# A change to a kernel

A Trainium2 kernel in Tile for eight cores. Each change is traced through the code before it is run; then its result is given, and at the end why.

## The inputs

From the reference program:

~~~python
kernel_name = 'mk_decoder_postln_d1_seqx_r4_33bc7c'
~~~

The reference program's inputs, by name, type and shape, before any split over the cores:

~~~text
x: bfloat16 [16, 256, 256]
ctx_2048: bfloat16 [16, 77, 512]
L0_attn_Wqkv: bfloat16 [256, 768]
L0_attn_Wproj: bfloat16 [256, 256]
L0_attn_bproj: bfloat16 [256]
L0_xattn_w_qkv: bfloat16 [768, 256]
L0_xattn_w_proj: bfloat16 [256, 256]
L0_xattn_b_proj: bfloat16 [256]
L0_ffn_router_w: bfloat16 [8, 256]
L0_ffn_router_b: bfloat16 [8]
L0_ffn_gate_w: bfloat16 [8, 1024, 256]
L0_ffn_up_w: bfloat16 [8, 1024, 256]
L0_ffn_down_w: bfloat16 [8, 256, 1024]
~~~

## The kernel

This version passes the check below.

~~~python
import contextlib
import concourse.bass as bass
import concourse.tile as tile
from concourse import mybir
from concourse.libnrt import PhysicalAddress, get_dma_mask_from_physical, logical_to_physical_core_id
FP32 = mybir.dt.float32
BF16 = mybir.dt.bfloat16
U32 = mybir.dt.uint32
AF = mybir.ActivationFunctionType
ALU = mybir.AluOpType
AX = mybir.AxisListType
B = 2
N = 256
C = 256
H = 16
D = 16
NC = 77
T = 4
E = 8
F = 1024
CAP = 96
MAIN = 64
REM = 32
EPS = 1e-5
NEG = -1e30
GROUPS = [list(range(8))]
def input_shard_spec():
    all8 = ("core_a", "core_b", "hbm")
    return {
        "x": (all8, None, None),
        "ctx_2048": (all8, None, None),
        "L0_ffn_gate_w": (all8, None, None),
        "L0_ffn_up_w": (all8, None, None),
        "L0_ffn_down_w": (all8, None, None),
    }
def first_bits(mask, n):
    out = 0
    for _ in range(n):
        low = mask & -mask
        assert low, "too few engines"
        out |= low
        mask ^= low
    return out
def bc(ap, pos, n):
    v = ap.unsqueeze(pos)
    shape = list(v.shape)
    shape[pos] = n
    return v.to_broadcast(shape)
def kernel(tc, ins, outs):
    nc = tc.nc
    ins = {k: v[tuple(slice(None) for _ in v.shape)] for k, v in ins.items()}
    x, ctx = ins["x"], ins["ctx_2048"]
    out = outs[0][:, :, :]
    wqkv, wproj, bproj = ins["L0_attn_Wqkv"], ins["L0_attn_Wproj"], ins["L0_attn_bproj"]
    wqkv2, wproj2, bproj2 = ins["L0_xattn_w_qkv"], ins["L0_xattn_w_proj"], ins["L0_xattn_b_proj"]
    rw, rb = ins["L0_ffn_router_w"], ins["L0_ffn_router_b"]
    gw, uw, dw = ins["L0_ffn_gate_w"], ins["L0_ffn_up_w"], ins["L0_ffn_down_w"]
    with contextlib.ExitStack() as ctxs, tc.sbuf_pool(name="sb", bufs=1) as sb, tc.psum_pool(name="ps", bufs=1) as ps, \
         tc.manual_schedule(engines={mybir.EngineType.PE, mybir.EngineType.Activation}):
        def tl(name, shape, dt=BF16, tag=None, bufs=1):
            return sb.tile(shape, dt, name=name, tag=tag or name, bufs=bufs)
        def bank(tag, shape, dt=FP32):
            return ps.tile(shape, dt, name=tag, tag=tag, bufs={"sc": 2, "av": 2, "m": 2}[tag])
        queue = []
        now = [0]
        def later(n, fn):
            queue.append((now[0] + n, len(queue), fn))
        def tick():
            now[0] += 1
            while True:
                due = [q for q in queue if q[0] <= now[0]]
                if not due:
                    return
                q = min(due, key=lambda q: q[:2])
                queue.remove(q)
                q[2]()
        def flush():
            while queue:
                tick()
        x_sb = [tl(f"x_sb{b}", [128, 2, C]) for b in range(B)]
        w_qkv = tl("w_qkv", [128, 2, 768])
        nc.sync.dma_start(x_sb[0][:], x[0].rearrange("(u p) c -> p u c", p=128))
        nc.scalar.dma_start(w_qkv[:], wqkv.rearrange("(k p) c -> p k c", p=128))
        nc.sync.dma_start(x_sb[1][:], x[1].rearrange("(u p) c -> p u c", p=128))
        raw = tl("raw", [128, 6144])
        gw_n = raw[:, 0:2048].rearrange("p (k c) -> p k c", c=C)
        uw_n = raw[:, 2048:4096].rearrange("p (k c) -> p k c", c=C)
        dw_n = raw[:, 4096:6144].rearrange("p (k c) -> p k c", c=F)
        nc.sync.dma_start(gw_n, gw.rearrange("e (k p) c -> p (e k) c", p=128))
        nc.scalar.dma_start(uw_n, uw.rearrange("e (k p) c -> p (e k) c", p=128))
        nc.sync.dma_start(dw_n, dw.rearrange("e (k p) c -> p (e k) c", p=128))
        w_proj = tl("w_proj", [128, 2, C])
        nc.scalar.dma_start(w_proj[:], wproj.rearrange("(k p) c -> p k c", p=128))
        bp_bc = tl("bp_bc", [128, C])
        nc.sync.dma_start(bp_bc[:], bproj.partition_broadcast(128))
        w2_n = tl("w2_n", [128, 6, C])
        nc.sync.dma_start(w2_n[:], wqkv2.rearrange("(k p) c -> p k c", p=128))
        ctx_sb = tl("ctx_sb", [NC, B, 512])
        nc.sync.dma_start(ctx_sb[:], ctx.rearrange("b m c -> m b c"))
        wp2_n = tl("wp2_n", [128, 2, C])
        nc.sync.dma_start(wp2_n[:], wproj2.rearrange("(k p) c -> p k c", p=128))
        bp2_bc = tl("bp2_bc", [128, C])
        nc.sync.dma_start(bp2_bc[:], bproj2.partition_broadcast(128))
        rw_n = tl("rw_n", [E, C])
        nc.sync.dma_start(rw_n[:], rw)
        rb_n = tl("rb_n", [1, E])
        nc.sync.dma_start(rb_n[:], rb.unsqueeze(0))
        ones = tl("ones", [128, 128])
        nc.vector.memset(ones[:], 1.0)
        warm = bank("av", [128, 512])
        for _ in range(20):
            nc.tensor.matmul(warm[:, 0:128], ones[:], ones[:], start=True, stop=True)
        ident = tl("ident", [128, 128])
        nc.gpsimd.affine_select(out=ident[:], in_=ones[:], pattern=[[-1, 128]], compare_op=ALU.is_equal,
                                fill=0.0, base=0, channel_multiplier=1)
        hmask = tl("hmask", [128, 8, 64])
        nc.gpsimd.memset(hmask[:], 1.0)
        nc.gpsimd.affine_select(out=hmask[:], in_=hmask[:], pattern=[[-16, 8], [0, 64]], compare_op=ALU.is_ge,
                                fill=0.0, base=0, channel_multiplier=1)
        nc.gpsimd.affine_select(out=hmask[:], in_=hmask[:], pattern=[[16, 8], [0, 64]], compare_op=ALU.is_ge,
                                fill=0.0, base=15, channel_multiplier=-1)
        identf = tl("identf", [128, 128], FP32)
        nc.gpsimd.tensor_copy(identf[:], ident[:])
        onesf = tl("onesf", [1, 128], FP32)
        nc.gpsimd.memset(onesf[:], 1.0)
        rb_f = tl("rb_f", [1, E], FP32)
        nc.gpsimd.tensor_copy(rb_f[:], rb_n[:])
        neghalf = tl("neghalf", [128, 1], FP32)
        nc.gpsimd.memset(neghalf[:], -0.5)
        KS = [0, 56, 120, 176]
        band = tl("band", [80, 4, 64])
        nc.gpsimd.memset(band[:], 0.0)
        for j in range(4):
            off = KS[j] - 64 * j
            nc.gpsimd.affine_select(out=band[:, j, :], in_=band[:, j, :], pattern=[[1, 64]], compare_op=ALU.is_ge,
                                    fill=NEG, base=8 - off, channel_multiplier=-1)
            nc.gpsimd.affine_select(out=band[:, j, :], in_=band[:, j, :], pattern=[[-1, 64]], compare_op=ALU.is_ge,
                                    fill=NEG, base=8 + off, channel_multiplier=1)
        v1 = [tl(f"v1{b}", [80, 4, H, 17]) for b in range(B)]
        v2 = [tl(f"v2{b}", [128, 2, H, 17]) for b in range(B)]
        ve = tl("ve", [NC, B, H, 17])
        for t_ in (v1[0], v1[1], v2[0], v2[1], ve):
            nc.gpsimd.memset(t_[:].rearrange("p a h e -> p (a h) e")[:, :, 16:17], 1.0)
        upper = tl("upper", [128, 128])
        nc.gpsimd.affine_select(out=upper[:], in_=ones[:], pattern=[[1, 128]], compare_op=ALU.is_gt,
                                fill=0.0, base=0, channel_multiplier=-1)
        iota_e = tl("iota_e", [128, E], FP32)
        nc.gpsimd.iota(iota_e[:], pattern=[[1, E]], base=0, channel_multiplier=0, allow_small_or_imprecise_dtypes=True)
        iota_s = tl("iota_s", [128, CAP])
        nc.gpsimd.iota(iota_s[:], pattern=[[1, CAP]], base=1, channel_multiplier=0, allow_small_or_imprecise_dtypes=True)
        x1b = [tl(f"x1b{b}", [128, 2, C], FP32) for b in range(B)]
        x1h = [tl(f"x1h{b}", [128, 2, C]) for b in range(B)]
        x2h = [tl(f"x2h{b}", [128, 2, C]) for b in range(B)]
        x2l = [tl(f"x2l{b}", [128, 2, C]) for b in range(B)]
        w_gu = tl("w_gu", [128, E, 4096])
        w_dn = tl("w_dn", [128, E, 2048])
        w_mine = tl("w_mine", [128, 6144])
        w2T = tl("w2T", [128, 2, 768])
        wp2T = tl("wp2T", [128, 2, C])
        rwT = tl("rwT", [128, 2, E], FP32)
        keT = tl("keT", [128, 2, B, NC])
        def ln_stats(src):
            st = tl("st", [128, 6], FP32, bufs=4)
            nc.vector.bn_stats(st[:], src)
            mv = tl("mv", [128, 2], FP32, bufs=4)
            nc.vector.bn_aggr(mv[:], st[:])
            rs = tl("rs", [128, 1], FP32, bufs=4)
            nc.vector.tensor_scalar_add(rs[:], mv[:, 1:2], EPS)
            nc.gpsimd.tensor_tensor(rs[:], rs[:], neghalf[:], op=ALU.pow)
            return mv[:, 0:1], rs[:]
        def normalise(eng, dst, src, mr):
            eng.tensor_scalar(dst, src, mr[0], mr[1], op0=ALU.subtract, op1=ALU.mult)
        def broadcast(dst, src):
            with tc.collective(replica_groups=GROUPS, shared_outs=[dst], sems=1) as cc:
                (recv,) = cc.sems
                inc = cc.remote_dma_broadcast_einops(dst, src, remote_sem=recv, repeat="R p f -> S p R f")
                cc.wait_inc(recv, inc, acquire=[dst])
        def to_rank0(cc, sem, dst, src):
            for arm in tc.SwitchCoreId([mybir.EngineType.Pool]):
                rank = arm.logical % 8
                root = logical_to_physical_core_id(arm.logical - rank, arm.node_id_4)
                pa = PhysicalAddress.from_phys(root, node_id=arm.node_id_4)
                mask = first_bits(get_dma_mask_from_physical(int(arm) % 128, root), 8)
                cc.remote_dma(dst[:, rank], src, remote_sem=sem, pid=pa.pnc, routing_id=pa.rid, dma_engine_mask=mask)
                if rank == 0:
                    cc.wait_inc(sem, 64, acquire=[dst])
        def weights():
            for wi, wn in enumerate((gw_n, uw_n)):
                for k in range(2):
                    pt = bank("m", [128, 1024], BF16)
                    for f in range(8):
                        nc.tensor.transpose(pt[:, f * 128:(f + 1) * 128], wn[:, f, k * 128:(k + 1) * 128], ident[:])
                    dst = w_mine[:, wi * 2048 + k * 1024: wi * 2048 + (k + 1) * 1024]
                    (nc.scalar.copy if k else nc.vector.tensor_copy)(dst, pt[:])
                    yield
            broadcast(w_gu[:], w_mine[:, 0:4096])
            for g in range(2):
                pt = bank("m", [128, 1024], BF16)
                for f4 in range(4):
                    f = g * 4 + f4
                    for k in range(2):
                        nc.tensor.transpose(pt[:, f4 * 256 + k * 128: f4 * 256 + (k + 1) * 128],
                                            dw_n[:, k, f * 128:(f + 1) * 128], ident[:])
                dst = w_mine[:, 4096 + g * 1024: 4096 + (g + 1) * 1024]
                (nc.scalar.copy if g else nc.vector.tensor_copy)(dst, pt[:])
                yield
            broadcast(w_dn[:], w_mine[:, 4096:6144])
            yield
        def setup2():
            for b in range(B):
                nc.gpsimd.tensor_copy(ve[:, b, :, 0:16], ctx_sb[:, b, 256:512].rearrange("m (h d) -> m h d", d=16))
            for k in range(2):
                pt = bank("m", [128, 1024], BF16)
                for m in range(6):
                    nc.tensor.transpose(pt[:, m * 128:(m + 1) * 128], w2_n[:, m, k * 128:(k + 1) * 128], ident[:])
                nc.vector.tensor_copy(w2T[:, k, :], pt[:, 0:768])
                yield
            pt = bank("m", [128, 1024], BF16)
            for k in range(2):
                for m in range(2):
                    nc.tensor.transpose(pt[:, k * 256 + m * 128:k * 256 + (m + 1) * 128], wp2_n[:, m, k * 128:(k + 1) * 128], ident[:])
                nc.tensor.transpose(pt[:, 512 + k * 8:512 + k * 8 + 8], rw_n[:, k * 128:(k + 1) * 128], ident[0:E, 0:E])
            nc.vector.tensor_copy(wp2T[:].rearrange("p k c -> p (k c)"), pt[:, 0:512])
            nc.vector.tensor_copy(rwT[:].rearrange("p k c -> p (k c)"), pt[:, 512:528])
            yield
            pt = bank("m", [128, 1024], BF16)
            for a in range(2):
                for b in range(B):
                    o = (a * 2 + b) * 128
                    nc.tensor.transpose(pt[:, o:o + NC], ctx_sb[:, b, a * 128:(a + 1) * 128], ident[0:NC, 0:NC])
            ptv = pt[:, 0:512].rearrange("p (a b m) -> p a b m", a=2, b=2)[:, :, :, 0:NC]
            nc.vector.tensor_copy(keT[:], ptv)
            yield
        def to_T(src):
            xT = tl("xT", [128, 2, 256], bufs=2)
            pt = bank("m", [128, 2, 2, 128], BF16)
            for k in range(2):
                for u in range(2):
                    nc.tensor.transpose(pt[:, k, u, :], src[:, u, k * 128:(k + 1) * 128], ident[:])
            nc.vector.tensor_copy(xT[:], pt[:].rearrange("p k u t -> p k (u t)"))
            return xT
        def project_q(xT, w, b):
            q = tl("q", [128, 2, 256])
            pq = bank("m", [128, 2, 256])
            for a in range(2):
                for k in range(2):
                    nc.tensor.matmul(pq[:, a, :], w[:, k, a * 128:(a + 1) * 128], xT[:, k, :], start=k == 0, stop=k == 1)
            nc.scalar.copy(q[:], pq[:])
            qm_t = tl("qm", [128, 6144], tag="raw") if b else tl("qm", [128, 4096])
            qm = qm_t[:, 0:4096].rearrange("p (a h q) -> p a h q", a=2, h=8)
            for a in range(2):
                nc.vector.tensor_mul(qm[:, a].rearrange("p h (r q) -> p h r q", r=4),
                                     bc(q[:, a, :].rearrange("p (r q) -> p r q", r=4), 1, 8), bc(hmask[:], 2, 4))
            return qm
        def project_k(xT, w):
            kT = tl("kT", [128, 2, 256], bufs=2)
            pq = bank("m", [128, 2, 256])
            for a in range(2):
                for k in range(2):
                    nc.tensor.matmul(pq[:, a, :], w[:, k, 256 + a * 128:256 + (a + 1) * 128], xT[:, k, :], start=k == 0, stop=k == 1)
            nc.scalar.copy(kT[:], pq[:])
            return kT
        def attn_tail(av, w, resid, done):
            avv = av[:, 0:H * 17].rearrange("p (h e) -> p h e", e=17)
            rc = tl("rc", [128, H], FP32, bufs=4)
            nc.vector.reciprocal(rc[:], avv[:, :, 16])
            ao = tl("ao", [128, H, 16], bufs=2)
            nc.vector.tensor_mul(ao[:], avv[:, :, 0:16], bc(rc[:], 2, 16))
            def step2():
                pt = bank("m", [128, 2, 128], BF16)
                for k in range(2):
                    nc.tensor.transpose(pt[:, k, :], ao[:].rearrange("p h d -> p (h d)")[:, k * 128:(k + 1) * 128], ident[:])
                aoT = tl("aoT", [128, 2, 128], bufs=2)
                (nc.vector.tensor_copy if w is wp2T else nc.scalar.copy)(aoT[:], pt[:])
                def step3():
                    pp = bank("m", [128, C])
                    for k in range(2):
                        nc.tensor.matmul(pp[:], aoT[:, k, :], w[:, k, :], start=k == 0, stop=k == 1)
                    y = tl("y", [128, C], FP32, bufs=2)
                    nc.vector.tensor_add(y[:], pp[:], resid)
                    done(y, ln_stats(y[:]))
                later(1, step3)
            later(1, step2)
        def p1_proj(b, st):
            for u in range(2):
                nc.gpsimd.tensor_add(x1b[b][:, u, :], x_sb[b][:, u, :], bp_bc[:])
            xT = to_T(x_sb[b])
            yield
            st["q"] = project_q(xT, w_qkv, b)
            yield
            st["k"] = project_k(xT, w_qkv)
            yield
            for jp in range(2):
                pv = bank("m", [128, 2, 256])
                for j2 in range(2):
                    c0 = KS[jp * 2 + j2]
                    for k in range(2):
                        nc.tensor.matmul(pv[0:80, j2, :], xT[:, k, c0:c0 + 80], w_qkv[:, k, 512:768], start=k == 0, stop=k == 1)
                (nc.vector.tensor_copy if jp else nc.scalar.copy)(
                    v1[b][:, 2 * jp:2 * jp + 2, :, 0:16], pv[0:80].rearrange("p j (h d) -> p j h d", d=16))
                yield
        def p1_attn(b, st):
            qT, kT = st["q"], st["k"]
            for jp in range(2):
                cell = {}
                for blk in range(2):
                    sc = bank("sc", [128, 2, 8, 64])
                    for j2 in range(2):
                        j = jp * 2 + j2
                        nc.tensor.matmul(sc[0:80, j2], kT[:, blk, KS[j]:KS[j] + 80], qT[:, blk, :, 64 * j:64 * j + 64],
                                         start=True, stop=False)
                        nc.tensor.matmul(sc[0:80, j2], ident[0:80, 0:80], bc(band[:, j, :], 1, 8), start=False, stop=True)
                    pT = tl("pT", [128, 1024], bufs=3)
                    pv = pT[0:80].rearrange("p (j h q) -> p j h q", j=2, h=8)
                    nc.scalar.activation(pv, sc[0:80], AF.Exp, scale=0.25)
                    def do_av(blk=blk, pv=pv, jp=jp, cell=cell):
                        if blk == 0:
                            cell["av"] = bank("av", [128, 512])
                        av = cell["av"]
                        for h8 in range(8):
                            h = blk * 8 + h8
                            for j2 in range(2):
                                nc.tensor.matmul(av[64 * j2:64 * j2 + 64, h * 17:(h + 1) * 17], pv[:, j2, h8, :],
                                                 v1[b][:, jp * 2 + j2, h, :], start=True, stop=True, tile_position=(0, 64 * j2))
                        if blk == 1:
                            def done(y, mr, u=jp):
                                normalise(nc.vector, x1h[b][:, u, :], y[:], mr)
                                normalise(nc.vector, x1b[b][:, u, :], y[:], mr)
                                nc.gpsimd.tensor_add(x1b[b][:, u, :], x1b[b][:, u, :], bp2_bc[:])
                            attn_tail(av, w_proj, x1b[b][:, jp, :], done)
                    later(2, do_av)
                    tick()
                    yield
        def p2_proj(b, st):
            x1T = to_T(x1h[b])
            yield
            st["q"] = project_q(x1T, w2T, b)
            yield
            st["k"] = project_k(x1T, w2T)
            yield
            pv = bank("m", [128, 2, 256])
            for u in range(2):
                for k in range(2):
                    nc.tensor.matmul(pv[:, u, :], x1T[:, k, u * 128:(u + 1) * 128], w2T[:, k, 512:768], start=k == 0, stop=k == 1)
            nc.vector.tensor_copy(v2[b][:, :, :, 0:16], pv[:].rearrange("p u (h d) -> p u h d", d=16))
            yield
        def p2_attn(b, st):
            qT, kT = st["q"], st["k"]
            cell = {}
            first = [True, True]
            for kb in range(3):
                kp = NC if kb == 0 else 128
                for blk in range(2):
                    for hh in range(2):
                        sc = bank("sc", [128, 4, 256])
                        lhs = keT[:, blk, b, :] if kb == 0 else kT[:, blk, (kb - 1) * 128:kb * 128]
                        for h2 in range(2):
                            h0 = hh * 4 + h2 * 2
                            nc.tensor.matmul(sc[0:kp, 2 * h2:2 * h2 + 2, :], lhs, qT[:, blk, h0:h0 + 2, :], start=True, stop=True)
                        pT = tl("pT", [128, 1024], bufs=3)
                        nc.scalar.activation(pT[0:kp], sc[0:kp].rearrange("p h q -> p (h q)"), AF.Exp, scale=0.25)
                        def do_av(kb=kb, kp=kp, blk=blk, hh=hh, pT=pT):
                            if not cell:
                                cell["av"] = [bank("av", [128, 512]) for _ in range(2)]
                            for h4 in range(4):
                                h = blk * 8 + hh * 4 + h4
                                vv = ve[:, b, h, :] if kb == 0 else v2[b][:, kb - 1, h, :]
                                for u in range(2):
                                    o = h4 * 256 + u * 128
                                    nc.tensor.matmul(cell["av"][u][:, h * 17:(h + 1) * 17], pT[0:kp, o:o + 128], vv,
                                                     start=first[u], stop=kb == 2, skip_group_check=True)
                                    first[u] = False
                            if kb == 2 and blk == 1 and hh == 1:
                                for u in range(2):
                                    def done(y, mr, u=u):
                                        x2f = tl("x2f", [128, C], FP32, bufs=2)
                                        st["x2f", u] = x2f
                                        normalise(nc.vector, x2f[:], y[:], mr)
                                        nc.gpsimd.tensor_copy(x2h[b][:, u, :], x2f[:])
                                        nc.gpsimd.tensor_sub(x2l[b][:, u, :], x2f[:], x2h[b][:, u, :])
                                    attn_tail(cell["av"][u], wp2T, x1b[b][:, u, :], done)
                        later(2, do_av)
                        tick()
                        yield
        def route(b, st):
            pt = bank("m", [128, 2, 2, 128])
            for u in range(2):
                for k in range(2):
                    nc.tensor.transpose(pt[:, u, k, :], s2[b]["x2f", u][:, k * 128:(k + 1) * 128], identf[:])
            x2T = tl("x2T", [128, 2, 2, 128], FP32)
            (nc.scalar.copy if b else nc.vector.tensor_copy)(x2T[:], pt[:])
            yield
            lgp = bank("m", [128, 2, E])
            for u in range(2):
                nc.tensor.matmul(lgp[:, u, :], onesf[0:1, :], rb_f[:], start=True, stop=False)
                for k in range(2):
                    nc.tensor.matmul(lgp[:, u, :], x2T[:, u, k, :], rwT[:, k, :], start=False, stop=k == 1)
            m8 = tl("m8", [128, 2, 8], FP32)
            i8 = tl("i8", [128, 2, 8], U32)
            for u in range(2):
                nc.vector.max(m8[:, u, :], lgp[:, u, :])
                nc.vector.max_index(i8[:, u, :], m8[:, u, :], lgp[:, u, :])
            oh = tl("oh", [128, 2, 2, E], FP32)
            nc.vector.tensor_tensor(oh[:], bc(bc(iota_e[:], 1, 2), 1, 2), bc(i8[:, :, 0:2], 3, E), op=ALU.is_equal)
            oh1, oh2 = oh[:, :, 0, :], oh[:, :, 1, :]
            A = tl("A", [128, 2, E])
            nc.vector.tensor_add(A[:], oh1, oh2)
            yield
            pos = bank("m", [128, 2, E])
            nc.tensor.matmul(pos[:], upper[:], A[:], start=True, stop=False, skip_group_check=True)
            nc.tensor.matmul(pos[:, 1, :], ones[:], A[:, 0, :], start=False, stop=True, skip_group_check=True)
            posm = tl("posm", [128, 2, E])
            nc.vector.scalar_tensor_tensor(posm[:], pos[:], 1.0, A[:], op0=ALU.add, op1=ALU.mult)
            P_t = tl("P_t", [128, 2, 768], tag="w_qkv")
            Pm = P_t[:, :, 0:512].rearrange("p u (e s) -> p u e s", e=E)
            Pr = P_t[:, :, 512:768].rearrange("p u (e s) -> p u e s", e=E)
            for u in range(2):
                nc.vector.tensor_tensor(Pm[:, u], bc(iota_s[:, 0:MAIN], 1, E), bc(posm[:, u, :], 2, MAIN), op=ALU.is_equal)
                nc.vector.tensor_tensor(Pr[:, u], bc(iota_s[:, MAIN:CAP], 1, E), bc(posm[:, u, :], 2, REM), op=ALU.is_equal)
            d = tl("d", [128, 2], FP32)
            nc.gpsimd.tensor_sub(d[:], m8[:, :, 0], m8[:, :, 1])
            th = tl("th", [128, 2], FP32)
            nc.scalar.activation(th[:], d[:], AF.Tanh, scale=0.5)
            gate = tl("gate", [128, 2, E], FP32)
            nc.gpsimd.tensor_sub(gate[:], oh1, oh2)
            nc.gpsimd.tensor_mul(gate[:], gate[:], bc(th[:], 2, E))
            nc.gpsimd.tensor_add(gate[:], gate[:], A[:])
            gateb = tl("gateb", [128, 2, E])
            nc.gpsimd.tensor_scalar_mul(gateb[:], gate[:], 0.5)
            G_t = tl("G_t", [128, 6, C], tag="w2_n")
            G_v = G_t[:].rearrange("p a c -> p (a c)").rearrange("p (u f) -> p u f", u=2)
            Gm = G_v[:, :, 0:512].rearrange("p u (e s) -> p u e s", e=E)
            Gr = G_v[:, :, 512:768].rearrange("p u (e s) -> p u e s", e=E)
            for u in range(2):
                nc.gpsimd.tensor_mul(Gm[:, u], Pm[:, u], bc(gateb[:, u, :], 2, MAIN))
                nc.gpsimd.tensor_mul(Gr[:, u], Pr[:, u], bc(gateb[:, u, :], 2, REM))
            st["G"] = Gm, Gr
            yield
            xg = tl("xg", [128, 2, E, CAP], bufs=2)
            st["xg"] = xg
            for P, n, s0 in ((Pm, MAIN, 0), (Pr, REM, MAIN)):
                for k in range(2):
                    px = bank("m", [128, E, n])
                    for u in range(2):
                        nc.tensor.matmul(px[:], x2h[b][:, u, k * 128:(k + 1) * 128], P[:, u].rearrange("p e s -> p (e s)"),
                                         start=u == 0, stop=u == 1)
                    (nc.vector.tensor_copy if k else nc.scalar.copy)(xg[:, k, :, s0:s0 + n], px[:])
                    yield
        def weights_T(b, st):
            Gm, Gr = st["G"]
            WT_t = tl("WT", [128, 2, 768], tag="WT" if b else "w2T")
            WT = WT_t[:].rearrange("p a c -> p (a c)").rearrange("p (a c) -> p a c", c=256)
            st["WT"] = WT
            for c in range(6):
                pt = bank("m", [128, 256], BF16)
                for u in range(2):
                    src = Gm[:, u, 2 * c:2 * c + 2, :] if c < 4 else Gr[:, u, 4 * (c - 4):4 * (c - 4) + 4, :]
                    nc.tensor.transpose(pt[:, u * 128:(u + 1) * 128], src.rearrange("p e s -> p (e s)"), ident[:])
                (nc.scalar.copy if b else nc.vector.tensor_copy)(WT[:, c, :], pt[:])
                yield
        def ffn(b, st):
            xg = st["xg"]
            cell = {}
            hts = {}
            def scatter(c, ysb, last):
                if not cell:
                    acc = cell["acc"] = bank("av", [128, 2, C])
                    for s, src in enumerate((x2h[b], x2l[b])):
                        nc.tensor.matmul(acc[:].rearrange("p u c -> p (u c)"), ident[:], src[:].rearrange("p u c -> p (u c)"),
                                         start=s == 0, stop=False, skip_group_check=True)
                for u in range(2):
                    nc.tensor.matmul(cell["acc"][:, u, :], st["WT"][:, c, u * 128:(u + 1) * 128], ysb[:],
                                     start=False, stop=last, skip_group_check=True)
            def down(c):
                es = [2 * c, 2 * c + 1] if c < 4 else range(4 * (c - 4), 4 * (c - 4) + 4)
                s0, n = (0, MAIN) if c < 4 else (MAIN, REM)
                yp = bank("m", [128, C])
                for f in range(8):
                    for q, e in enumerate(es):
                        nc.tensor.matmul(yp[n * q:n * q + n, :], hts[e][:, f, s0:s0 + n],
                                         w_dn[:, e, f * 256:(f + 1) * 256],
                                         start=f == 0, stop=f == 7, tile_position=(0, n * q), skip_group_check=True)
                ysb = tl("ysb", [128, C], bufs=2)
                nc.scalar.copy(ysb[:], yp[:])
                later(1, lambda: scatter(c, ysb, c == 5))
            for e in range(E):
                hT = tl("hT", [128, 8, CAP], bufs=6)
                hts[e] = hT
                for f2 in range(2):
                    gu = bank("sc", [128, 2, 512])
                    guv = gu[:, :, 0:4 * CAP].rearrange("p w (q s) -> p w q s", q=4)
                    for w in range(2):
                        for q in range(4):
                            f = f2 * 4 + q
                            for k in range(2):
                                o = w * 2048 + k * 1024 + f * 128
                                nc.tensor.matmul(guv[:, w, q, :], w_gu[:, e, o:o + 128], xg[:, k, e, :], start=k == 0, stop=k == 1)
                    sg = tl("sg", [128, 4, CAP], bufs=2)
                    nc.scalar.activation(sg[:], guv[:, 0], AF.Silu)
                    nc.vector.tensor_mul(hT[:, 4 * f2:4 * f2 + 4, :], sg[:], guv[:, 1])
                    if f2 == 1 and e % 2:
                        later(2, lambda c=e // 2: down(c))
                    if f2 == 1 and e % 4 == 3:
                        later(3, lambda c=4 + e // 4: down(c))
                    tick()
                    yield
            st["cell"] = cell
        def landing(b, st):
            ev_t = tl(f"every{b}", [128, 6144], tag="raw" if b == 0 else "w_mine")
            st["ev"] = ev = ev_t[:, 0:16 * C].rearrange("p (r f) -> p r f", r=8)
            nc.gpsimd.memset(ev, 0.0)
        def finish(b, st):
            acc = st["cell"]["acc"]
            res = tl("res", [128, 2, C], tag=f"x_sb{b}")
            for u in range(2):
                mr = ln_stats(acc[:, u, :])
                normalise(nc.vector, res[:, u, :], acc[:, u, :], mr)
            ev = st["ev"]
            to_rank0(home, home.sems[b], ev, res[:].rearrange("p t c -> p (t c)"))
            ov = out.rearrange("(r b) (u p) c -> b u p r c", b=2, p=128)
            ev4 = ev.rearrange("p r (t c) -> p r t c", c=C)
            for u in range(2):
                (nc.scalar if b and u else nc.sync).dma_start(ov[b, u], ev4[:, :, u, :])
            yield
        s1, s2, s3 = [{}, {}], [{}, {}], [{}, {}]
        def idle(n):
            for _ in range(n):
                yield
        def take(g, n):
            for _ in range(n):
                next(g)
                yield
        def pairs(g):
            for _ in g:
                next(g, None)
                yield
        def chain(*gs):
            for g in gs:
                yield from g
        def interleave(main, side, per=1):
            for _ in main:
                for _ in range(per):
                    next(side, None)
            for _ in side:
                pass
        def run(g, ticks=False):
            for _ in g:
                if ticks:
                    tick()
        run(p1_proj(0, s1[0]))
        interleave(p1_attn(0, s1[0]), weights(), 2)
        run(chain(p1_proj(1, s1[1]), setup2()), ticks=True)
        a1 = p1_attn(1, s1[1])
        next(a1), next(a1)
        interleave(a1, p2_proj(0, s2[0]), 2)
        interleave(p2_attn(0, s2[0]), chain(idle(8), p2_proj(1, s2[1])))
        r0, r1 = route(0, s3[0]), route(1, s3[1])
        interleave(p2_attn(1, s2[1]), chain(idle(6), take(r0, 3)))
        dummy = tl("dummy", [128, 1], FP32)
        nc.scalar.activation(dummy[:], neghalf[:], AF.Silu)
        run(r0)
        w0, w1 = weights_T(0, s3[0]), weights_T(1, s3[1])
        for b in range(B):
            landing(b, s3[b])
        home = ctxs.enter_context(tc.collective(replica_groups=GROUPS, shared_outs=[s3[0]["ev"], s3[1]["ev"]], sems=2))
        interleave(ffn(0, s3[0]), chain(idle(3), pairs(w0), idle(2), take(r1, 2), idle(1), take(r1, 1), idle(1), pairs(r1)))
        interleave(ffn(1, s3[1]), chain(pairs(w1), idle(2), finish(0, s3[0])))
        flush()
        run(finish(1, s3[1]))
        ctxs.close()
~~~

## The check

Each version is built for the chip and then run in the instruction-level simulator with its race detector on. The run must end, and the outputs must be finite and agree with the reference within bounds. A version can fail by a data race, a semaphore race, a deadlock, NaN or inf, wrong values, a read of memory that it has not written, or a refusal by the build. The simulator fills memory that was never written with NaN and refuses most reads of bytes that still belong to an earlier tile. Tile gives a tile its slot at its first write; tiles of one tag take their slots in the order in which the code first writes them, while other ready work may be reordered; a deadlock over slots is found when the kernel is built.

## Change 1, to the kernel above

~~~diff
--- before.py
+++ after.py
@@ -121,10 +121,6 @@
                                 fill=0.0, base=15, channel_multiplier=-1)
         identf = tl("identf", [128, 128], FP32)
         nc.gpsimd.tensor_copy(identf[:], ident[:])
-        onesf = tl("onesf", [1, 128], FP32)
-        nc.gpsimd.memset(onesf[:], 1.0)
-        rb_f = tl("rb_f", [1, E], FP32)
-        nc.gpsimd.tensor_copy(rb_f[:], rb_n[:])
         neghalf = tl("neghalf", [128, 1], FP32)
         nc.gpsimd.memset(neghalf[:], -0.5)
         KS = [0, 56, 120, 176]
@@ -315,7 +311,7 @@
                     nc.scalar.activation(pv, sc[0:80], AF.Exp, scale=0.25)
                     def do_av(blk=blk, pv=pv, jp=jp, cell=cell):
                         if blk == 0:
-                            cell["av"] = bank("av", [128, 512])
+                            cell["av"] = bank("m" if b else "av", [128, 512])
                         av = cell["av"]
                         for h8 in range(8):
                             h = blk * 8 + h8
@@ -392,7 +388,7 @@
             yield
             lgp = bank("m", [128, 2, E])
             for u in range(2):
-                nc.tensor.matmul(lgp[:, u, :], onesf[0:1, :], rb_f[:], start=True, stop=False)
+                nc.tensor.matmul(lgp[:, u, :], ones[0:1, :], rb_n[:], start=True, stop=False)
                 for k in range(2):
                     nc.tensor.matmul(lgp[:, u, :], x2T[:, u, k, :], rwT[:, k, :], start=False, stop=k == 1)
             m8 = tl("m8", [128, 2, 8], FP32)
@@ -462,14 +458,16 @@
             xg = st["xg"]
             cell = {}
             hts = {}
-            def scatter(c, ysb, last):
+            ys_t = tl("ys", [128, 4096], tag="qm")
+            ys = ys_t[:, 0:6 * C].rearrange("p (a c) -> p a c", c=C)
+            def scatter(c, last):
                 if not cell:
                     acc = cell["acc"] = bank("av", [128, 2, C])
                     for s, src in enumerate((x2h[b], x2l[b])):
                         nc.tensor.matmul(acc[:].rearrange("p u c -> p (u c)"), ident[:], src[:].rearrange("p u c -> p (u c)"),
                                          start=s == 0, stop=False, skip_group_check=True)
                 for u in range(2):
-                    nc.tensor.matmul(cell["acc"][:, u, :], st["WT"][:, c, u * 128:(u + 1) * 128], ysb[:],
+                    nc.tensor.matmul(cell["acc"][:, u, :], st["WT"][:, c, u * 128:(u + 1) * 128], ys[:, c, :],
                                      start=False, stop=last, skip_group_check=True)
             def down(c):
                 es = [2 * c, 2 * c + 1] if c < 4 else range(4 * (c - 4), 4 * (c - 4) + 4)
@@ -480,9 +478,11 @@
                         nc.tensor.matmul(yp[n * q:n * q + n, :], hts[e][:, f, s0:s0 + n],
                                          w_dn[:, e, f * 256:(f + 1) * 256],
                                          start=f == 0, stop=f == 7, tile_position=(0, n * q), skip_group_check=True)
-                ysb = tl("ysb", [128, C], bufs=2)
-                nc.scalar.copy(ysb[:], yp[:])
-                later(1, lambda: scatter(c, ysb, c == 5))
+                nc.scalar.copy(ys[:, c, :], yp[:])
+                if b:
+                    later(1, lambda: scatter(c, c == 5))
+                elif c == 5:
+                    later(1, lambda: [scatter(i, i == 5) for i in range(6)])
             for e in range(E):
                 hT = tl("hT", [128, 8, CAP], bufs=6)
                 hts[e] = hT
@@ -495,9 +495,16 @@
                             for k in range(2):
                                 o = w * 2048 + k * 1024 + f * 128
                                 nc.tensor.matmul(guv[:, w, q, :], w_gu[:, e, o:o + 128], xg[:, k, e, :], start=k == 0, stop=k == 1)
-                    sg = tl("sg", [128, 4, CAP], bufs=2)
-                    nc.scalar.activation(sg[:], guv[:, 0], AF.Silu)
-                    nc.vector.tensor_mul(hT[:, 4 * f2:4 * f2 + 4, :], sg[:], guv[:, 1])
+                    hv = hT[:, 4 * f2:4 * f2 + 4, :]
+                    if exps[0]:
+                        sg = tl("sg", [128, 4, CAP], FP32, bufs=2)
+                        nc.scalar.activation(sg[:], guv[:, 0], AF.Tanh, scale=0.5)
+                        nc.vector.scalar_tensor_tensor(sg[:], sg[:], 1.0, guv[:, 0], op0=ALU.add, op1=ALU.mult)
+                        nc.vector.scalar_tensor_tensor(hv, sg[:], 0.5, guv[:, 1], op0=ALU.mult, op1=ALU.mult)
+                    else:
+                        sg = tl("sgb", [128, 4, CAP], tag="sg", bufs=2)
+                        nc.scalar.activation(sg[:], guv[:, 0], AF.Silu)
+                        nc.vector.tensor_mul(hv, sg[:], guv[:, 1])
                     if f2 == 1 and e % 2:
                         later(2, lambda c=e // 2: down(c))
                     if f2 == 1 and e % 4 == 3:
@@ -528,6 +535,12 @@
                 yield
         def take(g, n):
             for _ in range(n):
+                next(g)
+                yield
+        exps = [True]
+        def halves(g, n):
+            for _ in range(n):
+                yield
                 next(g)
                 yield
         def pairs(g):
@@ -550,20 +563,25 @@
         run(p1_proj(0, s1[0]))
         interleave(p1_attn(0, s1[0]), weights(), 2)
         run(chain(p1_proj(1, s1[1]), setup2()), ticks=True)
+        run(p2_proj(0, s2[0]))
         a1 = p1_attn(1, s1[1])
-        next(a1), next(a1)
-        interleave(a1, p2_proj(0, s2[0]), 2)
-        interleave(p2_attn(0, s2[0]), chain(idle(8), p2_proj(1, s2[1])))
+        interleave(p2_attn(0, s2[0]), chain(idle(8), take(a1, 1), idle(1), take(a1, 1)))
         r0, r1 = route(0, s3[0]), route(1, s3[1])
-        interleave(p2_attn(1, s2[1]), chain(idle(6), take(r0, 3)))
-        dummy = tl("dummy", [128, 1], FP32)
-        nc.scalar.activation(dummy[:], neghalf[:], AF.Silu)
-        run(r0)
         w0, w1 = weights_T(0, s3[0]), weights_T(1, s3[1])
+        run(a1)
+        tick(), tick()
+        next(r0)
+        tick(), tick()
+        next(r0)
+        run(p2_proj(1, s2[1]))
+        next(r0)
         for b in range(B):
             landing(b, s3[b])
         home = ctxs.enter_context(tc.collective(replica_groups=GROUPS, shared_outs=[s3[0]["ev"], s3[1]["ev"]], sems=2))
-        interleave(ffn(0, s3[0]), chain(idle(3), pairs(w0), idle(2), take(r1, 2), idle(1), take(r1, 1), idle(1), pairs(r1)))
+        f0 = ffn(0, s3[0])
+        interleave(p2_attn(1, s2[1]), chain(idle(1), pairs(r0), halves(f0, 4)))
+        exps[0] = False
+        interleave(f0, chain(pairs(w0), idle(3), take(r1, 2), idle(1), take(r1, 1), idle(1), pairs(r1)))
         interleave(ffn(1, s3[1]), chain(pairs(w1), idle(2), finish(0, s3[0])))
         flush()
         run(finish(1, s3[1]))
~~~

### Trace

**Step 1: the hunks in order.**
- `onesf` and `rb_f` go, with their Pool fills.
- `do_av` of `p1_attn`: the accumulator is `bank("m" if b else "av", ...)`, so b=1 takes tag `m`.
- `route`: the bias matmul reads `ones[0:1, :]` and `rb_n`.
- `ffn`: `ys` on tag `qm` replaces `ysb`. For b=0 all six scatters come after `down(5)`.
- `ffn`: the activation is Tanh plus two DVE ops while `exps[0]`, else Silu. Tag `sg` carries both dtypes.
- `exps` and `halves` are added.
- Driver: `p2_proj(0)` runs alone, `a1` runs inside and after `p2_attn(0)`, `p2_proj(1)` comes after `a1`, and `ffn(0)` starts inside `p2_attn(1)`.

**Step 2: bias matmul operands.** Are they legal and written? `ones` is bf16, set by `nc.vector.memset`; `rb_n` is bf16 [1, 8], loaded by DMA. Both operands are on partition 0, K=1, output [128, 8]. The later matmuls of that group are fp32, but each matmul has two operands of one dtype and PSUM accumulates fp32. The only uses of `onesf` and `rb_f` in the printed code were these. Closed.

**Step 3: `ys`.** Is each chunk written before its scatter, and is tag `qm` free? The `qm` of `p2_proj(0)` is last read by the score matmuls of `p2_attn(0)`, which are emitted before `ffn(0)`. Let the last iteration of `ffn(0)` start at tick n: `down(3)` is due n+2 and `down(5)` n+3, then the list of scatters n+4. Chunk 3 therefore precedes chunk 5. `ffn(1)` reaches e=1, f2=1 on its fourth iteration, so its first `down` falls at n+6, after the b=0 scatters. `finish(0)` runs on the sixth side call, after `cell["acc"]` exists at n+4. Closed by `elif c == 5`.

**Step 4: Tanh form.** (tanh(g/2)+1)·g·0.5·u equals silu(g)·u. Each DVE op has one PSUM tensor input (`guv[:, 0]`, then `guv[:, 1]`) and `sg` in SBUF. The Trainium skill allows at most one PSUM tensor input per VectorE instruction; this holds.

**Step 5: tick state before the interleave.** `p1_attn(0)` makes 4 ticks. The ticked run of `p1_proj(1)` (5 yields) and `setup2` (4) brings `now` to 13. The last b=0 `step3` falls at tick 7, so the queue is empty and `x1h[0]` is complete when `run(p2_proj(0))` is emitted.

**Step 6: `p2_attn(0)` with `a1`.** Iteration i queues do_i two ticks ahead. Iterations 1 to 8 have idle sides. After iteration 8 `now`=21 and the queue is [do8].
- Iteration 9: do9 due 23; tick 22 runs do8; the side runs `a1` step 1, A1 due 24; tick 23 runs do9.
- Iteration 10: do10 due 25; tick 24 runs A1, whose `blk == 0` takes an `m` bank.
- Iteration 11: do11 due 26; tick 25 runs do10; `a1` step 2, A2 due 27; tick 26 runs do11.
- Iteration 12: do12 due 28, index 1; tick 27 runs A2. `attn_tail` queues S2A (step2 of b=1, u=0), due 28, index 1.

Between ticks 24 and 27 no other `m` tile is made, and `attn_tail`'s DVE reads release this bank. This first half is safe. The `pT` tiles never exceed their 3 slots here.

**Step 7: `run(a1)`, the second half.** `a1` step 3 at now=27 queues A3, due 29, index 2. Tick 28: do12 and S2A tie at (28, 1), and `min` takes the earlier entry, do12. It calls `attn_tail` for both u of b=0, queuing S2B0 (29, 2) and S2B1 (29, 3). Then S2A runs: `pt` on `m`, copy into an `aoT` tile (call it aoT_A), and S3A is queued (29, 3).

`a1` step 4 queues A4, due 30. At tick 29 the queue order is A3 (29,2), S2B0 (29,2), S2B1 (29,3), S3A (29,3). That is the emission order.

**Step 8: do the slots suffice at tick 29?** Tag `m` has 2 banks by `"m": 2`; `aoT` has `bufs=2`.
- A3, jp=1, blk=0: `cell["av"] = bank("m" if b else "av", ...)` takes bank one. Its second half of heads is written by A4 at tick 30, and only then does `attn_tail` read it. It stays held through tick 29.
- S2B0: `pt` takes bank two; the DVE copy fills aoT_B0. The `aoT` slots now hold aoT_A, waiting for S3A, and aoT_B0, waiting for its own `step3` at tick 30. Bank two is released.
- S2B1: `pt` takes bank two. Its copy into aoT_B1 needs an `aoT` slot, and neither is free.
- S3A: `pp = bank("m", [128, C])` needs a bank. Bank one is held by the A3 accumulator and bank two by the `pt` of S2B1.

The cycle: `pt` of S2B1 is released by the copy to aoT_B1; the copy needs aoT_A or aoT_B0 released; aoT_A is released only by S3A's matmuls, and aoT_B0 by a later `step3`; S3A's `pp` needs an `m` bank; bank one waits for A4, behind S3A on the PE.

Can reordering break it? PE is under `manual_schedule`, and tiles of one tag are first written in code order, so `pp` cannot go before the `pt` of S2B1. The copy is on DVE, which is free to reorder, but it lacks a slot, not a turn. The cycle stands on every schedule.

**Step 9: was it only the tag?** With the b=1 accumulator on `av`, `pp` would get the other `m` bank and S3A would go on. But both `av` banks belong to `p2_attn(0)` until do12's tails, so the move to `m` pays with the bank that this tick needs.

**Step 10: remaining places.** `p2_proj(1)` takes tag `raw` after all four `a1` steps have been emitted, so `qm` of `p1_proj(1)` has no later reader. The gate `sg` has both dtypes on one tag, sized to the larger. `landing(0)` takes `raw` before `p2_attn(1)` has read its `qm` in `raw`: `nc.gpsimd.memset(ev, 0.0)` is the next tile on that single slot, while the score matmuls of `p2_attn(1)` on the previous tile are traced after it. This is a second place where release and first write stand in doubtful order. Tile may hold the Pool memset until those reads, since only `finish` needs it, though the collective's entry follows it; how that entry waits is not in the printed lines.

**Step 11: weighing.** The slot cycle at tick 29 is certain from the printed counts: two `m` banks, two `aoT` slots, and the order A3, S2B0, S2B1, S3A. It would be found while slots are assigned, before any value is computed. The `raw` question comes later and is less certain. The forecast is a deadlock reported by the build.

Verdict before the run: it deadlocks (chance of passing: 4 in 100).

### Result

The version deadlocked.

~~~text
concourse.bass_interp.DeadlockException: Deadlock detected!
Tile m_831 (needed by I-832, InstMatmult from kernel.py::274) is waiting for a slot of tag 'm' (without tag= or offset=, a tile's tag is its name) of pool 'ps' (bufs=2); all of that tag's slots are held by m_804, m_826.
Tile aoT_829 (needed by I-830, InstTensorCopy from kernel.py::270) is waiting for a slot of tag 'aoT' (without tag= or offset=, a tile's tag is its name) of pool 'sb' (bufs=2); all of that tag's slots are held by aoT_795, aoT_824.
If the tiles on a line above must be live at the same time, raise bufs= for their tag or give some of them another tag.
Core 0, ins I-833, InstMatmult from kernel.py::274 deadlocked waiting for instruction I-832, InstMatmult from kernel.py::274 to start in instruction I-833
Core 0, ins I-835, InstTensorTensor from kernel.py::276 deadlocked waiting for instruction I-833, InstMatmult from kernel.py::274 to complete in instruction I-835
Core 0, ins I-837, InstBNStats from kernel.py::160 deadlocked waiting for instruction I-835, InstTensorTensor from kernel.py::276 to complete in instruction I-837
Core 0, ins I-839, InstBNStatsAggregate from kernel.py::162 deadlocked waiting for instruction I-837, InstBNStats from kernel.py::160 to complete in instruction I-839
Core 0, ins I-841, InstTensorScalarPtr from kernel.py::164 deadlocked waiting for instruction I-839, InstBNStatsAggregate from kernel.py::162 to complete in instruction I-841
Core 0, ins I-842, InstTensorTensor from kernel.py::165 deadlocked waiting for instruction I-841, InstTensorScalarPtr from kernel.py::164 to complete in instruction I-842
Core 0, ins I-843, InstTensorScalarPtr from kernel.py::168 deadlocked waiting for instruction I-842, InstTensorTensor from kernel.py::165 to complete in instruction I-843
Core 0, ins I-843, InstTensorScalarPtr from kernel.py::168 deadlocked waiting for instruction I-835, InstTensorTensor from kernel.py::276 to complete in instruction I-843
[cut]
~~~

## Trying a fix

Step 8 found it: `m_831` is S3A's `pp`; `m_804` the A3 accumulator, `m_826` the `pt` of S2B1; `aoT_829` is aoT_B1, `aoT_795` aoT_A, `aoT_824` aoT_B0. The tails must drain before A3. Step 10's `raw` order is mended by landing after `p2_attn(1)`.

~~~diff
--- before.py
+++ after.py
@@ -569,4 +569,5 @@
         r0, r1 = route(0, s3[0]), route(1, s3[1])
         w0, w1 = weights_T(0, s3[0]), weights_T(1, s3[1])
+        tick(), tick()
         run(a1)
         tick(), tick()
@@ -576,9 +577,9 @@
         run(p2_proj(1, s2[1]))
         next(r0)
+        f0 = ffn(0, s3[0])
+        interleave(p2_attn(1, s2[1]), chain(idle(1), pairs(r0), halves(f0, 4)))
         for b in range(B):
             landing(b, s3[b])
         home = ctxs.enter_context(tc.collective(replica_groups=GROUPS, shared_outs=[s3[0]["ev"], s3[1]["ev"]], sems=2))
-        f0 = ffn(0, s3[0])
-        interleave(p2_attn(1, s2[1]), chain(idle(1), pairs(r0), halves(f0, 4)))
         exps[0] = False
         interleave(f0, chain(pairs(w0), idle(3), take(r1, 2), idle(1), take(r1, 1), idle(1), pairs(r1)))
~~~

Ticks 28 and 29 now run do12, S2A, S2B0, S2B1 and S3A with no accumulator in `m`, so `pp` gets a bank and frees aoT_A. A3 moves to tick 31 and A4 to 32, with no `m` tile between. No space is added, which matters because SBUF is nearly full. A remaining risk is the early `ffn(0)` steps, which the deadlock hid. Chance of passing: 80 in 100.

The patched version passed the check.

The run confirms that the cycle is gone and no other fault shows; the patched version was not run on a chip. The patch cures the fault. "The tails must drain before A3" is too strong: at tick 29 only S3A has to get past, and a third `aoT` slot would also break the cycle, given space. It gives up A3's overlap with those tails and the early `landing`. No run tested the `landing` hunk alone, so "mended" is unproven.

## Why change 1 failed

The deciding rule is in the message and in the code's order: both `m` slots are held, and neither can be released before the waiting matmul of S3A. The slot of `m_804` waits for A4, which stands behind S3A on PE, and PE keeps code order under `manual_schedule`. The slot of `m_826` waits for a DVE copy that lacks an `aoT` slot, and S3A's own matmuls would free the first of those.

Before the change, b=1 kept its accumulator on `av` and all four steps of `a1` came before `p2_attn(0)`. Its last `step3` fell at tick 20 and do12 at tick 30, so the tails did not meet.

On a chip. The build stops while the instructions are being ordered, so no program exists and nothing reaches a chip.

The trace in hindsight. Step 8 decided it, on the order that steps 6 and 7 worked out, and the message bears it out. Recounted, `now` is 13 after 4 + 9 ticks, and A3, S2B0, S2B1 and S3A sort as (29,2), (29,2), (29,3), (29,3). Step 10's doubt over `nc.gpsimd.memset(ev, 0.0)` on `raw` rests partly on unprinted lines. The patched version puts `landing` after `p2_attn(1)` and so avoids the question: its pass does not show whether the earlier order would have failed.

To carry over. When a change of interleaving makes tiles of different chains live together in one tag, list the tick queue in emission order and count the live tiles of every tag in the chain. More pending tails than slots is not itself a fault: the patched version also has three tails pending at tick 29. It deadlocks when every release of a full tag depends on the tile that waits for it. Check above all a long-lived accumulator moved into the tag that the short-lived tiles share.
